# A change to a kernel

A Trainium2 kernel in raw Bass. Each change is traced through the code before it is run; then its result is given, and at the end why.

## The inputs

From the reference program:

~~~python
kernel_name = 'mk_adj_resnorm_d4_adj_r2_50ebd6'
~~~

The reference program's inputs, by name, type and shape:

~~~text
x: float32 [2048, 256]
adj: float32 [2048, 2048]
L0_gnn_t: float32 [1]
L0_gnn_weight: float32 [256, 256]
L2_gnn_Wq: float32 [256, 2048]
L2_gnn_Wk: float32 [256, 2048]
L2_gnn_Wv: float32 [256, 2048]
L2_gnn_Wout: float32 [2048, 256]
L3_gnn_weight: float32 [256, 256]
L3_gnn_bias: float32 [256]
~~~

## The kernel

This version passes the check below. Parts that the changes do not touch are left out, as marked.

~~~python
from contextlib import ExitStack
import concourse.bass as bass
from concourse import mybir
ALU = mybir.AluOpType
ACT = mybir.ActivationFunctionType
AX_X = mybir.AxisListType.X
F32 = mybir.dt.float32
F32R = mybir.dt.float32r
BF16 = mybir.dt.bfloat16
U8 = mybir.dt.uint8
P = 128
BANK = 512
# ... lines 13 to 16 left out
DMA = 16
START = 1
def plain(ap):
    return ap.bitcast(F32)
def graph_layers(nc, x, adj, mix, w0, wq, wk, wv, wout, w3, bias, out):
    N, D = x.shape
    T = N // P
    K = D // P
    H = wq.shape[1] // D
    C = H
    R = N // H
    PAIRS = T // 2
    HALF = N // 2
    GROUPS = N // BANK
    TPB = BANK // P
    assert K == 2 and R == 2 * P and C * R == N and C == PAIRS and 2 * D == BANK
    bias_scratch = nc.dram_tensor("bias_scratch", (N, N), F32, kind="Internal").ap()
# ... lines 34 to 39 stand in the diff
        return scope.enter_context(nc.sbuf_tensor(name, shape, dtype))
    spent, fresh, of_block = [], [], []
    def sem(scope, name):
        made = scope.enter_context(nc.semaphore(name))
        spent.append(made)
        fresh.append(made)
        return made
    def next_block():
        of_block[:] = fresh
        fresh.clear()
        return nc.Block()
    def start(engine, n, of):
        for s in of_block[n::of]:
            engine.sem_inc(s, START)
# ... lines 54 to 64 left out
    def sems(scope, name, n=2):
        return [sem(scope, f"{name}{i}") for i in range(n)]
    with whole:
        ident = sb(whole, "ident", [P, P])
        eps_col = sb(whole, "eps_col", [P, 1])
        masked_col = sb(whole, "masked_col", [P, 1])
        class Projection:
# ... lines 72 to 97 left out
            def transposes(self, pe, i, k, tile):
                pe.wait_ge(self.low_done[k], START + i)
                for kk in range(K):
                    mm = pe.transpose(self.xT_bank[k][:, kk * P:(kk + 1) * P], tile[:, kk * P:(kk + 1) * P], ident[:])
# ... lines 102 to 104 left out
            def high(self, act, i, k):
                act.wait_ge(self.xT_full[k], START + i + 1)
                act.wait_ge(self.y_full[k], START + i)
                act.activation(self.xT_high[k][:], self.turned(k), ACT.Copy).then_inc(self.high_done[k], 1)
            def low(self, dve, i, k):
                dve.wait_ge(self.high_done[k], START + i + 1)
                dve.tensor_tensor(self.xT_low[k][:], self.turned(k), plain(self.xT_high[k][:]),
                                  ALU.subtract).then_inc(self.low_done[k], 1)
            def products(self, pe, i, k):
                pe.wait_ge(self.low_done[k], START + i + 1)
                pe.wait_ge(self.y_read[k], START + self.y_reads * i)
                for kk in range(K):
                    for n, (a, b) in enumerate(((self.xT_high[k], self.w_high), (self.xT_high[k], self.w_low),
                                                (self.xT_low[k], self.w_high))):
                        mm = pe.matmul(self.y_bank[k][:, 0:D], a[:, kk, :], b[:, kk, :], start=(kk == 0 and n == 0),
# ... lines 120 to 130 left out
        class RowProducts:
            def __init__(self, scope, tag, right, o_read):
# ... lines 133 to 135 left out
                self.turn_bank, self.o_bank = (
                    [scope.enter_context(nc.psum_tensor(f"{tag}_{n}_bank{b}", [P, BANK], F32)) for b in range(2)]
# ... lines 138 to 144 left out
            def turns(self, pe, i, k, g, cols):
                b = g % 2
                pe.wait_ge(self.low_done[b], START + self.uses(i, k, g))
                for a in range(TPB):
                    mm = pe.transpose(self.turn_bank[b][:, a * P:(a + 1) * P], cols(a), ident[:])
                mm.then_inc(self.turned[b], 1)
            def bank(self, b):
                return self.turn_bank[b][:].rearrange("p (a n) -> p a n", a=TPB)
            def high(self, act, i, k, g):
                b = g % 2
                act.wait_ge(self.turned[b], START + self.uses(i, k, g) + 1)
                act.activation(self.high_part[b][:], self.bank(b), ACT.Copy).then_inc(self.high_done[b], 1)
            def low(self, dve, i, k, g):
                b = g % 2
                dve.wait_ge(self.high_done[b], START + self.uses(i, k, g) + 1)
                dve.tensor_tensor(self.low_part[b][:], self.bank(b), plain(self.high_part[b][:]),
                                  ALU.subtract).then_inc(self.low_done[b], 1)
# ... lines 162 to 232 left out
        with front:
# ... lines 234 to 252 left out
            with ExitStack() as s1:
                wv_rows = [sb(s1, f"wv_rows{k}", [P, K, D]) for k in range(2)]
                xT_bank, y_bank, wvt_bank = (
                    [s1.enter_context(nc.psum_tensor(f"{n}_bank{k}", [P, BANK], F32)) for k in range(2)]
# ... lines 257 to 266 left out
                with next_block() as block:
# ... lines 268 to 299 left out
                    def _(pe):
                        start(pe, 2, 5)
                        def turn_values(i, k):
                            pe.wait_ge(wv_in[k], START + DMA * (i + 1))
                            pe.wait_ge(wvt_ready[k], START + i)
                            for dk in range(K):
                                for kk in range(K):
                                    mm = pe.transpose(wvt_bank[k][:, dk * D + kk * P:dk * D + (kk + 1) * P],
# ... lines 308 to 371 left out
            with ExitStack() as s2:
# ... lines 373 to 396 left out
                degree = [sb(s2, f"degree{k}", [P, 1]) for k in range(2)]
                inv_degree = [sb(s2, f"inv_degree{k}", [P, 1]) for k in range(2)]
                sum_mark = [sb(s2, f"sum_mark{b}", [P, BANK], BF16) for b in range(2)]
                head_part = sems(s2, "head_part", GROUPS)
                inc_done = sems(s2, "inc_done", GROUPS)
                inc_summed = sems(s2, "inc_summed", GROUPS)
                degree_done = sems(s2, "degree_done")
                inv_degree_done = sems(s2, "inv_degree_done")
                x1_stored = sems(s2, "x1_stored")
                with next_block() as block:
                    @block.sync
                    def _(sp):
                        start(sp, 0, 5)
                        def layer0():
# ... lines 411 to 422 left out
                                        store(i, k, u)
                                        load_next(i, k, u)
# ... lines 425 to 432 stand in the diff
                            sp.wait_ge(zero_sum_done, START + 1)
                            sp.dma_start(zeros_scratch.rearrange("(t p) o -> p t o", p=P), zero_sum[:].rearrange(
                                "p (t o) -> p t o", o=1), allow_slow_non_contiguous=True).then_inc(zeros_stored, DMA)
                        def layer1():
# ... lines 437 to 441 left out
                            def store(i, k):
                                sp.wait_ge(norm1.normed[k], START + i + 1)
                                sp.dma_start(x1_scratch[bass.ds((2 * i + k) * P, P), :], x1_tile[k][:]).then_inc(
# ... lines 445 to 698 left out
        clear_spent()
        late = ExitStack()
# ... lines 701 to 707 stand in the diff
            xT_low = sb(s4, "xT_low", [P, K, R], F32R)
            wo_raw = sb(s4, "wo_raw", [P, K, D])
# ... lines 710 to 720 left out
            kT_high = sb(s4, "kT_high", [P, K, N], F32R)
            kT_low = sb(s4, "kT_low", [P, K, N], F32R)
            vals = sb(s4, "vals", [P, T, 2, D], F32R)
            masked_in = [sb(s4, f"masked_in{b}", [P, N]) for b in range(2)]
            probs = [sb(s4, f"probs{b}", [P, N]) for b in range(2)]
            pT_high = sb(s4, "pT_high", [P, T, P], F32R)
            pT_low = sb(s4, "pT_low", [P, T, P], F32R)
# ... lines 728 to 734 stand in the diff
            least = sb(s4, "least", [P, T])
            least_tmp = sb(s4, "least_tmp", [P, T])
            chunk_max = [sb(s4, f"chunk_max{b}", [P, GROUPS]) for b in range(2)]
# ... lines 738 to 740 left out
            chunk_sum = [sb(s4, f"chunk_sum{b}", [P, GROUPS]) for b in range(2)]
# ... lines 742 to 744 left out
            s_bank, t_bank, o_bank, m_bank = (
                [s4.enter_context(nc.psum_tensor(f"{n}_bank{b}", [P, BANK], F32)) for b in range(2)]
                for n in ("s", "t", "o", "m"))
            total_in = sem(s4, "total_in")
            count_in = sem(s4, "count_in")
            least_done = sem(s4, "least_done")
            x1_in = sem(s4, "x1_in")
            xT_full = sem(s4, "xT_full")
            xT_high_done = sem(s4, "xT_high_done")
            xT_low_done = sem(s4, "xT_low_done")
            wo_in = sem(s4, "wo_in")
            wo_high_done = sem(s4, "wo_high_done")
            wo_low_done = sem(s4, "wo_low_done")
# ... lines 758 to 764 left out
            wq_in = sem(s4, "wq_in")
            wq_high_done = sem(s4, "wq_high_done")
            wq_low_done = sem(s4, "wq_low_done")
            q_full = sem(s4, "q_full")
            q_high_done = sem(s4, "q_high_done")
            q_low_done = sem(s4, "q_low_done")
            bias_in = sems(s4, "bias_in")
            s_full = sems(s4, "s_full")
            s_done = sems(s4, "s_done")
            first_max_done = sem(s4, "first_max_done")
# ... lines 775 to 786 left out
            o_done = sems(s4, "o_done")
            piece_in = sem(s4, "piece_in")
# ... lines 789 to 797 stand in the diff
            half_scale = 0.5 * float(D) ** -0.5
            PAIRS_C = C // 2
            halves = lambda bank: bank[:].rearrange("p (k n) -> p k n", k=K)
            def three_products(pe, dst, left, right, kk_range, cols, last_sem):
                for kk in kk_range:
                    for n, (a, b) in enumerate(((left[0], right[0]), (left[0], right[1]), (left[1], right[0]))):
                        mm = pe.matmul(dst, a[:, kk, cols], b[:, kk, :], start=(kk == 0 and n == 0),
                                       stop=(kk == K - 1 and n == 2))
                return mm
            with next_block() as block:
                @block.sync
                def _(sp):
# ... lines 810 to 823 left out
                    def load_masked(c, use):
                        for b in range(2):
                            sp.wait_ge(neg_done[b], START + use)
                            sp.dma_start(masked_in[b][:], bias_rows[b, bass.ds(c, 1)].rearrange("o r m -> (o r) m")
                                         ).then_inc(bias_in[b], DMA)
# ... lines 829 to 844 left out
                    def head(h, more):
# ... lines 846 to 848 left out
                        with sp.Fori(1, C) as c:
                            load_query_weights(c, h * C + c)
                            load_piece(h, c, h * C + c)
# ... lines 852 to 862 stand in the diff
                @block.tensor
                def _(pe):
                    start(pe, 1, 5)
                    def turn_x(h):
                        pe.wait_ge(x1_in, START + DMA * (h + 1))
                        for kk in range(K):
                            for a in range(2):
                                mm = pe.transpose(m_bank[0][:, kk * R + a * P:kk * R + (a + 1) * P],
                                                  x1_head[:, a, kk * P:(kk + 1) * P], ident[:])
                        mm.then_inc(xT_full, 1)
                    def fold_values(h, jj, k):
# ... lines 874 to 876 left out
                        for a in range(2):
                            mm = three_products(pe, m_bank[0][:, a * D:(a + 1) * D], (wvt_high[k], wvt_low[k]),
                                                (wo_high, wo_low), range(K), slice(a * P, (a + 1) * P), None)
                        mm.then_inc(fold_full[k], 1)
                    def keys(h, jj, k):
# ... lines 882 to 886 left out
                        for dh in range(K):
                            mm = three_products(pe, m_bank[1][:, dh * R:(dh + 1) * R], (wk_high[k], wk_low[k]),
                                                (xT_high, xT_low), range(K), slice(dh * P, (dh + 1) * P), None)
                        mm.then_inc(k_full[k], 1)
                    def values(h, jj, k):
# ... lines 892 to 895 left out
                        for a in range(2):
                            mm = three_products(pe, o_bank[k][:, a * D:(a + 1) * D], (xT_high, xT_low),
                                                (fold_high[k], fold_low[k]), range(K), slice(a * P, (a + 1) * P), None)
                        mm.then_inc(v_full[k], 1)
                    def queries(use):
                        pe.wait_ge(wq_low_done, START + use + 1)
                        for dh in range(K):
                            mm = three_products(pe, m_bank[1][:, dh * R:(dh + 1) * R], (wq_high, wq_low),
                                                (xT_high, xT_low), range(K), slice(dh * P, (dh + 1) * P), None)
                        mm.then_inc(q_full, 1)
                    def scores(b, use, j):
                        bank = j % 2
# ... lines 908 to 910 left out
                        for dh in range(K):
                            for n, (a, kT) in enumerate(((qT_high, kT_high), (qT_high, kT_low), (qT_low, kT_high))):
                                mm = pe.matmul(s_bank[bank][:], a[:, dh, b * P:(b + 1) * P],
# ... lines 914 to 916 left out
                    def turns(b, use, g):
                        pe.wait_ge(exp_done[b], START + GROUPS * use + g + 1)
                        pe.wait_ge(pT_low_done[g % 2], START + 2 * (2 * use + b) + g // 2)
                        for a in range(TPB):
                            at = (g * TPB + a) * P
                            mm = pe.transpose(t_bank[g % 2][:, a * P:(a + 1) * P], probs[b][:, at:at + P], ident[:])
                        mm.then_inc(t_full[g % 2], 1)
                    def weigh(h, b, use, g):
# ... lines 925 to 930 left out
                        for t in range(g * TPB, (g + 1) * TPB):
                            pe.matmul(o_bank[b][:], pT_high[:, t, :], vals[:, t, :, :].rearrange("p s d -> p (s d)"),
                                      start=(t == 0), stop=False)
                            mm = pe.matmul(o_bank[b][:, 0:D], pT_low[:, t, :], vals[:, t, 0, :], start=False,
# ... lines 935 to 951 left out
                    def step(h, b, use, next_queries=False, next_head=False):
# ... lines 953 to 965 left out
                        for g in range(1, GROUPS):
                            weigh(h, b, use, g)
                    def last_step(h, use, next_head):
# ... lines 969 to 972 left out
                        if next_head:
# ... lines 974 to 993 stand in the diff
                            values(h, jj, 0)
# ... lines 995 to 1020 left out
                def _(act):
                    start(act, 2, 5)
                    def split_x(h):
                        act.wait_ge(xT_full, START + h + 1)
                        act.activation(xT_high[:], halves(m_bank[0]), ACT.Copy).then_inc(xT_high_done, 1)
# ... lines 1026 to 1053 left out
                    def evacuate_queries(use):
                        act.wait_ge(q_full, START + use + 1)
                        act.activation(qT_high[:], halves(m_bank[1]), ACT.Copy, scale=half_scale).then_inc(
                            q_high_done, 1)
# ... lines 1058 to 1125 left out
                def _(pool):
                    start(pool, 4, 5)
                    def low(dst, source, high):
                        return pool.tensor_tensor(dst, source, plain(high), ALU.subtract)
# ... lines 1130 to 1132 left out
                    def split_keys_weights(h, jj, k):
                        n = PAIRS_C * h + jj
                        pool.wait_ge(wvt_high_done[k], START + n + 1)
                        low(wvt_low[k][:], wvt_raw[k][:], wvt_high[k][:]).then_inc(wvt_low_done[k], 1)
                        pool.wait_ge(wk_high_done[k], START + n + 1)
                        low(wk_low[k][:], wk_raw[k][:], wk_high[k][:]).then_inc(wk_low_done[k], 1)
                    def split_query_weights(use):
                        pool.wait_ge(wq_high_done, START + use + 1)
                        low(wq_low[:], wq_raw[:], wq_high[:]).then_inc(wq_low_done, 1)
# ... lines 1142 to 1146 left out
                    def pair_piece(use):
                        pool.wait_ge(piece_in, START + DMA * (use + 1))
                        pool.wait_ge(piece_added, START + use)
                        pool.tensor_tensor(piece_sum[:], adj_piece[:, 0, :], adj_piece[:, 1, :], ALU.add).then_inc(
                            piece_paired, 1)
                    def add_piece(c):
                        mine = column_sum[:, bass.ds(c * R, R)]
                        pool.tensor_tensor(mine, mine, piece_sum[:], ALU.add).then_inc(piece_added, 1)
# ... lines 1155 to 1159 left out
                    def head(h, more):
                        with pool.Fori(1, PAIRS_C) as jj:
                            for k in range(2):
                                split_keys_weights(h, jj, k)
                        with pool.Fori(1, C) as c:
# ... lines 1165 to 1171 stand in the diff
                    with pool.Fori(0, H - 1) as h:
                        head(h, True)
                    head(H - 1, False)
                @block.vector
                def _(dve):
                    start(dve, 3, 5)
                    def low(dst, source, high):
                        return dve.tensor_tensor(dst, source, plain(high), ALU.subtract)
                    def split_x(h):
                        dve.wait_ge(xT_high_done, START + h + 1)
                        low(xT_low[:], halves(m_bank[0]), xT_high[:]).then_inc(xT_low_done, 1)
                    def fold_low_part(h, jj, k):
                        dve.wait_ge(fold_high_done[k], START + PAIRS_C * h + jj + 1)
                        low(fold_low[k][:], halves(m_bank[0]), fold_high[k][:]).then_inc(fold_low_done[k], 1)
                    def keys_low_part(h, jj, k):
                        at = bass.ds((2 * jj + k) * R, R)
                        dve.wait_ge(k_high_done[k], START + PAIRS_C * h + jj + 1)
                        low(kT_low[:, :, at], halves(m_bank[1]), kT_high[:, :, at]).then_inc(k_low_done[k], 1)
                    def values_low_part(h, jj, k):
                        at = bass.ds(2 * (2 * jj + k), 2)
                        dve.wait_ge(v_high_done[k], START + PAIRS_C * h + jj + 1)
                        low(vals[:, at, 1, :], halves(o_bank[k]), vals[:, at, 0, :]).then_inc(v_low_done[k], 1)
                    def evacuate_queries(use):
                        dve.wait_ge(q_high_done, START + use + 1)
                        dve.scalar_tensor_tensor(out=qT_low[:], in0=halves(m_bank[1]), scalar=half_scale,
                                                 in1=plain(qT_high[:]), op0=ALU.mult, op1=ALU.subtract).then_inc(
                            q_low_done, 1)
# ... lines 1199 to 1260 left out
                    def step(b, use, c, next_queries=False, next_head=None, finished=None):
# ... lines 1262 to 1264 left out
                        dve.wait_ge(bias_in[1 - b], START + DMA * (use + b + 1))
# ... lines 1266 to 1281 left out
                        if finished is not None:
# ... lines 1283 to 1286 left out
                        if next_queries:
                            evacuate_queries(use + 1)
# ... lines 1289 to 1297 stand in the diff
                        if next_head is not None:
                            keys_low_part(next_head, 0, 0)
                        prob_low(1, use, 3)
                        denominator(1, use, c, lambda j: None)
                        if next_head is not None:
                            fold_low_part(next_head, 0, 1)
                            evacuate_queries(use + 1)
                        add_head(1, use, c)
                    def head(h, next_head):
# ... lines 1307 to 1315 left out
                        dve.wait_ge(bias_in[0], START + DMA * (use + 1))
# ... lines 1317 to 1324 left out
                        dve.tensor_copy(vals[:, T - 2:T, 0, :], halves(o_bank[1])).then_inc(v_high_done[1], 1)
                        values_low_part(h, PAIRS_C - 1, 1)
                        if next_head is not None:
# ... lines 1328 to 1330 left out
                            step(0, h * C + C - 1, C - 1, next_head=next_head)
                            last_step(h * C + C - 1, C - 1, next_head)
                        else:
                            step(0, h * C, 0, next_queries=True)
                            step(1, h * C, 0, finished=0)
                            with dve.Fori(1, C - 1) as c:
                                step(0, h * C + c, c, next_queries=True, finished=c - 1)
# ... lines 1338 to 1345 stand in the diff
                            for b in range(2):
                                await_statistics(b, C - 1)
# ... lines 1348 to 1353 stand in the diff
                        least_done, 1)
                    dve.wait_ge(least_done, START + 2)
# ... lines 1356 to 1366 stand in the diff
        clear_spent()
        PIECES = T // 2
        RING = 4
        with ExitStack() as s5:
# ... lines 1371 to 1378 stand in the diff
                                     for n in ("high", "low"))
            z, stats, mean_var, dev, inv, shift = (
                sb(s5, f"{n}3", [P, TPB, w])
                for n, w in (("z", D), ("stats", 6), ("mean_var", 2), ("dev", 1), ("inv", 1), ("shift", 1)))
# ... lines 1383 to 1391 stand in the diff
            high_done, low_done, used = (sems(s5, f"piece_{n}") for n in ("high_done", "low_done", "used"))
            z_done, stats_done, var_done, dev_done, inv_done, shift_done, normed, out_stored = (
                sem(s5, f"{n}3") for n in ("z_done", "stats_done", "var_done", "dev_done", "inv_done", "shift_done",
                                           "normed", "out_stored"))
            splits = lambda q, p: q * (PIECES // 2) + p // 2
            with next_block() as block:
                @block.sync
                def _(sp):
                    start(sp, 0, 5)
                    proj.load_weight(sp)
                    sp.dma_start(bias_all[:], bias.partition_broadcast(P)).then_inc(bias_in, DMA)
                    adj_tiles = adj.rearrange("(a r c) n -> a r c n", a=2, c=C)
                    def load_piece(q, p):
                        a, c = 2 * p // C, 2 * p % C
                        sp.dma_start(pieces[p % RING][:], adj_tiles[a, :, c:c + 2, bass.ds(q * BANK, BANK)]).then_inc(
                            pieces_in[p % RING], DMA)
                    def reload_piece(q, p):
                        sp.wait_ge(low_done[p % 2], START + splits(q, p) - RING // 2 + 1)
# ... lines 1410 to 1421 stand in the diff
                        for p in range(RING):
                            reload_piece(q + 1, p)
                    for p in range(RING, PIECES):
                        reload_piece(GROUPS - 1, p)
                @block.gpsimd
                def _(pool):
                    start(pool, 1, 5)
                    pool.wait_ge(xb_in, START + DMA)
                    pool.wait_ge(bias_in, START + DMA)
                    for t in range(T):
                        pool.tensor_tensor(xb[:, t, :], xb[:, t, :], bias_all[:], ALU.add).then_inc(biased, 1)
                @block.tensor
                def _(pe):
                    start(pe, 2, 5)
                    def turn(i, k):
                        pe.wait_ge(x2_done[k], START + i + 1)
# ... lines 1438 to 1440 left out
                    pe.wait_ge(proj.w_low_done, START + 1)
# ... lines 1442 to 1446 left out
                    for k in range(2):
                        pe.wait_ge(proj.y_read[k], START + PAIRS)
                    with pe.Fori(0, GROUPS) as q:
                        for p in range(PIECES):
# ... lines 1451 to 1453 left out
                            for a in range(TPB):
                                for e in range(2):
                                    for n, (left, part) in enumerate(((piece_high, 0), (piece_high, 1),
                                                                      (piece_low, 0))):
                                        mm = pe.matmul(
                                            banks[:, bass.ds(q % 2, 1), a, 0:D].rearrange("p o d -> p (o d)"),
                                            left[p % 2][:, e, a * P:(a + 1) * P], scaled[:, 2 * p + e, part, :],
                                            start=(p == 0 and e == 0 and n == 0),
                                            stop=(p == PIECES - 1 and e == 1 and n == 2))
                            mm.then_inc(used[p % 2], 1)
                @block.scalar
                def _(act):
# ... lines 1466 to 1472 stand in the diff
                    def apply_norm(i):
                        t = 2 * i + 1
                        mine = total[:, bass.ds(t, 1), :].rearrange("p o d -> p (o d)")
                        act.activation(mine, mine, ACT.Identity, bias=shift_all[:, bass.ds(t, 1)],
                                       scale=inv_all[:, bass.ds(t, 1)]).then_inc(x2_done[1], 1)
                    act.wait_ge(shift_all_done, START + 1)
                    apply_norm(0)
                    proj.high(act, 0, 0)
                    apply_norm(1)
                    proj.high(act, 0, 1)
                    act.wait_ge(dis_done, START + 1)
                    apply_norm(2)
                    with act.Fori(0, PAIRS - 3) as i:
                        scaled_high(i, 0)
                        proj.high(act, i + 1, 0)
# ... lines 1488 to 1498 stand in the diff
                        act.activation(piece_high[p % 2][:], pieces[p % RING][:], ACT.Copy).then_inc(
                            high_done[p % 2], 1)
                    def norm_root(q):
                        act.wait_ge(var_done, START + TPB * (q + 1))
                        act.activation(dev[:, :, 0], mean_var[:, :, 1], ACT.Sqrt, bias=eps_col[:, 0:1]).then_inc(
                            dev_done, 1)
                    def norm_apply(q):
# ... lines 1506 to 1508 left out
                                           scale=inv[:, a, :]).then_inc(normed, 1)
# ... lines 1510 to 1516 stand in the diff
                            high_part(q, p)
# ... lines 1518 to 1521 left out
                    norm_root(GROUPS - 1)
                    norm_apply(GROUPS - 1)
                    act.wait_ge(out_stored, START + DMA * GROUPS)
                @block.vector
                def _(dve):
                    start(dve, 4, 5)
                    dve.sem_inc(z_done, TPB)
                    dve.wait_ge(dev_all_done, START + 1)
                    dve.reciprocal(inv_all[:], dev_all[:]).then_inc(inv_all_done, 1)
                    dve.wait_ge(inv_all_done, START + 1)
                    dve.scalar_tensor_tensor(out=shift_all[:], in0=mean_var_all[:, :, 0], scalar=-1.0, in1=inv_all[:],
                                             op0=ALU.mult, op1=ALU.mult).then_inc(shift_all_done, 1)
                    dve.wait_ge(shift_all_done, START + 1)
                    def apply_norm(i):
                        t = 2 * i
                        mine = total[:, bass.ds(t, 1), :].rearrange("p o d -> p (o d)")
                        dve.tensor_scalar(mine, mine, inv_all[:, bass.ds(t, 1)], shift_all[:, bass.ds(t, 1)], ALU.mult,
                                          ALU.add).then_inc(x2_done[0], 1)
                    def scaled_low(i, k):
                        t = 2 * i + k
                        proj.y_low(dve, i, k, part_of(scaled, t, 1), part_of(scaled, t, 0), dis[:, bass.ds(t, 1)])
                    apply_norm(0)
                    apply_norm(1)
                    dve.wait_ge(root_done, START + 1)
                    dve.reciprocal(dis[:], root[:]).then_inc(dis_done, 1)
                    proj.split_weight_low(dve)
                    proj.low(dve, 0, 0)
                    proj.low(dve, 0, 1)
                    dve.wait_ge(dis_done, START + 1)
                    apply_norm(2)
                    with dve.Fori(0, PAIRS - 3) as i:
                        scaled_low(i, 0)
                        proj.low(dve, i + 1, 0)
# ... lines 1555 to 1565 stand in the diff
                                          ALU.subtract).then_inc(low_done[p % 2], 1)
                    def residual(q, a):
                        t = TPB * q + a
# ... lines 1569 to 1578 stand in the diff
                    def variance(a):
                        dve.bn_aggr(mean_var[:, a, :], stats[:, a, :]).then_inc(var_done, 1)
                    def scale_and_shift(q):
                        dve.wait_ge(dev_done, START + q + 1)
                        dve.reciprocal(inv[:, :, 0], dev[:, :, 0]).then_inc(inv_done, 1)
# ... lines 1584 to 1590 stand in the diff
                            if 0 < p <= TPB:
                                dve.wait_ge(stats_done, START + TPB * (q - 1) + p)
                            low_part(q, p)
# ... lines 1594 to 1605 left out
                    dve.wait_ge(stats_done, START + TPB * GROUPS)
# ... lines 1607 to 1611 left out
def kernel(**inputs):
# ... lines 1613 to 1618 left out
    for name in _INS:
        a = _np.ascontiguousarray(inputs[name])
        arrays[f"in_{name}_dram"] = a
        args.append(nc.dram_tensor(f"in_{name}_dram", a.shape, _mybir.dt.from_np(a.dtype), kind="ExternalInput").ap())
    for i, (shape, dtype) in enumerate(_OUTS):
        dt = _mybir.dt.from_np(_np.dtype(dtype))
        args.append(nc.dram_tensor(f"out_{i}_dram", shape, dt, kind="ExternalOutput").ap())
# ... lines 1626 to 1629 left out
~~~

## The check

Each version is built for the chip and then run in the instruction-level simulator with its race detector on. The run must end, and the outputs must be finite and agree with the reference within bounds. A version can fail by a data race, a semaphore race, a deadlock, NaN or inf, wrong values, a read of memory that it has not written, or a refusal by the build. The simulator fills memory that was never written with NaN and refuses most reads of bytes that still belong to an earlier tile. The race detector takes semaphore waits and drains, with what follows from them, as order. Queue order serves between TensorE's matmuls and transposes, except in the row-tile case below; on another engine it does not order a compute instruction's write after an earlier compute instruction's read, whatever the distance. It also counts as data races, when nothing orders them, two engines on one PSUM bank and 32-partition quadrant, reads included; two matmuls from different row tiles of one tiling mode into one bank and quadrant; and two Pool instructions in which different Q7 cores both read or both write the same 16 partitions, the cores being counted from each operand's start partition. A wait on an engine's compute instruction covers its earlier compute instructions. Most reads of SBUF or PSUM bytes last written under another tensor's name are refused, padding included.

## Change 1, to the kernel above

~~~diff
--- before.py
+++ after.py
@@ -34,6 +34,7 @@
     wvt_scratch = nc.dram_tensor("wvt_scratch", (C, P, K, D), F32, kind="Internal").ap()
     x1_scratch = nc.dram_tensor("x1_scratch", (N, D), F32, kind="Internal").ap()
     x2_scratch = nc.dram_tensor("x2_scratch", (N, D), F32, kind="Internal").ap()
+    dis_scratch = nc.dram_tensor("dis_scratch", (N, 1), F32, kind="Internal").ap()
     zeros_scratch = nc.dram_tensor("zeros_scratch", (N, 1), F32, kind="Internal").ap()
     whole = ExitStack()
     def sb(scope, name, shape, dtype=F32):
@@ -425,8 +426,6 @@
                             for k in range(2):
                                 for u in range(2):
                                     store(PAIRS - 1, k, u)
-                            for k in range(2):
-                                for u in range(2):
                                     sp.wait_ge(positives_counted[2 * k + u], START + PAIRS)
                                     sp.dma_start(half_rows[k][u][:], adj[k * P:(k + 1) * P, u * HALF:(u + 1) * HALF]
                                                  ).then_inc(half_in[k][u], DMA)
@@ -701,7 +700,7 @@
         whole.enter_context(late)
         total = sb(late, "total", [P, T, D])
         mean_var_all = sb(late, "mean_var_all", [P, T, 2])
-        degree_all = sb(late, "degree_all", [P, 2 * T])
+        degree = sb(late, "degree", [P, T])
         with ExitStack() as s4:
             x1_head = sb(s4, "x1_head", [P, 2, D])
             xT_high = sb(s4, "xT_high", [P, K, R], F32R)
@@ -728,7 +727,6 @@
             column_sum = sb(s4, "column_sum", [P, N])
             adj_piece = sb(s4, "adj_piece", [P, 2, R])
             piece_sum = sb(s4, "piece_sum", [P, R])
-            ones_col = sb(s4, "ones_col", [P, 1])
             stats2 = [sb(s4, f"stats2_{b}", [P, 6]) for b in range(2)]
             mean_var2 = [sb(s4, f"mean_var2_{b}", [P, 2]) for b in range(2)]
             zero_count = sb(s4, "zero_count", [P, T])
@@ -789,9 +787,8 @@
             column_sum_zeroed = sem(s4, "column_sum_zeroed")
             piece_paired = sem(s4, "piece_paired")
             piece_added = sem(s4, "piece_added")
-            ones_done = sem(s4, "ones_done")
-            degree_full = sem(s4, "degree_full")
-            degree_out = sem(s4, "degree_out")
+            sums_turned = sem(s4, "sums_turned")
+            degree_done = sem(s4, "degree_done")
             stats2_done = sems(s4, "stats2_done")
             var2_done = sems(s4, "var2_done")
             var2_kept = sems(s4, "var2_kept")
@@ -852,11 +849,11 @@
                             load_masked(c, h * C + c)
                         if more:
                             load_head(h + 1)
+                    sp.dma_start(zero_count[:].rearrange("p (a c) -> p a c", a=2),
+                                 zeros_scratch.rearrange("(a r c) o -> r a (c o)", a=2, c=C)).then_inc(count_in, DMA)
                     load_head(0)
                     sp.dma_start(total[:].rearrange("p (a c) d -> p a (c d)", a=2),
                                  x1_scratch.rearrange("(a r c) d -> r a (c d)", a=2, c=C)).then_inc(total_in, DMA)
-                    sp.dma_start(zero_count[:].rearrange("p (a c) -> p a c", a=2),
-                                 zeros_scratch.rearrange("(a r c) o -> r a (c o)", a=2, c=C)).then_inc(count_in, DMA)
                     with sp.Fori(0, H - 1) as h:
                         head(h, True)
                     head(H - 1, False)
@@ -974,20 +971,20 @@
                             first_of_head(h + 1, lambda n: parts[n]())
                         else:
                             parts[0]()
-                            degrees()
+                            turn_column_sums()
                             for part in parts[1:]:
                                 part()
-                    def degrees():
+                    def turn_column_sums():
                         permuted = column_sum[:].rearrange("p (a r c) -> p a c r", a=2, c=C)
-                        pe.wait_ge(ones_done, START + 1)
                         pe.wait_ge(piece_added, START + H * C)
-                        for t in range(T):
-                            pe.matmul(m_bank[0][:, t:t + 1], permuted[:, t // C, t % C, :], ones_col[:],
-                                      start=True, stop=True)
-                        for t in range(T):
-                            mm = pe.matmul(m_bank[0][:, T + t:T + t + 1], column_sum[:, t * P:(t + 1) * P],
-                                           ones_col[:], start=True, stop=True)
-                        mm.then_inc(degree_full, 1)
+                        for g in range(GROUPS):
+                            bank = m_bank[g % 2]
+                            if g >= 2:
+                                pe.wait_ge(degree_done, START + g - 1)
+                            for t in range(g * TPB, (g + 1) * TPB):
+                                mm = pe.transpose(bank[:, t % TPB * P:(t % TPB + 1) * P],
+                                                  permuted[:, t // C, t % C, :], ident[:])
+                            mm.then_inc(sums_turned, 1)
                     def head(h, more):
                         with pe.Fori(0, PAIRS_C - 1) as jj:
                             keys(h, jj, 1)
@@ -1165,7 +1162,6 @@
                             query_weights_and_piece(c, h * C + c)
                         if more:
                             split_first_weights(h + 1)
-                    pool.memset(ones_col[:], 1.0).then_inc(ones_done, 1)
                     pool.memset(column_sum[:], 0.0).then_inc(column_sum_zeroed, 1)
                     pool.wait_ge(column_sum_zeroed, START + 1)
                     split_first_weights(0)
@@ -1289,9 +1285,16 @@
                         if next_head is not None:
                             split_x(next_head)
                         add_head(b, use, c)
+                    def add_column_sums(g):
+                        dve.wait_ge(sums_turned, START + g + 1)
+                        dve.tensor_reduce(degree[:, g * TPB:(g + 1) * TPB], m_bank[g % 2][:].rearrange(
+                            "p (t n) -> p t n", t=TPB), AX_X, ALU.add).then_inc(degree_done, 1)
                     def last_step(use, c, next_head):
                         prob_low(1, use, 0)
                         prob_low(1, use, 1)
+                        if next_head is None:
+                            for g in range(GROUPS):
+                                add_column_sums(g)
                         if next_head is not None:
                             fold_low_part(next_head, 0, 0)
                         prob_low(1, use, 2)
@@ -1338,8 +1341,6 @@
                                 step(1, h * C + c, c, finished=c)
                             step(0, h * C + C - 1, C - 1, finished=C - 2)
                             last_step(h * C + C - 1, C - 1, None)
-                            dve.wait_ge(degree_full, START + 1)
-                            dve.tensor_copy(degree_all[:], m_bank[0][:, 0:2 * T]).then_inc(degree_out, 1)
                             for b in range(2):
                                 await_total(b, h * C + C - 1, C - 1)
                                 statistics(b, C - 1)
@@ -1348,6 +1349,11 @@
                                 variance(b)
                             for b in range(2):
                                 keep_variance(b, C - 1)
+                    split_x(0)
+                    fold_low_part(0, 0, 0)
+                    keys_low_part(0, 0, 0)
+                    fold_low_part(0, 0, 1)
+                    evacuate_queries(0)
                     dve.wait_ge(count_in, START + DMA)
                     dve.tensor_scalar(least[:], zero_count[:], 0.0, 0.5 * MASKED, ALU.is_gt, ALU.mult).then_inc(least_done, 1)
                     dve.tensor_scalar(least_tmp[:], zero_count[:], 0.0, NEVER, ALU.is_equal, ALU.mult).then_inc(
@@ -1356,11 +1362,6 @@
                     dve.tensor_tensor(least[:], least[:], least_tmp[:], ALU.add).then_inc(least_done, 1)
                     dve.wait_ge(least_done, START + 3)
                     dve.wait_ge(total_in, START + DMA)
-                    split_x(0)
-                    fold_low_part(0, 0, 0)
-                    keys_low_part(0, 0, 0)
-                    fold_low_part(0, 0, 1)
-                    evacuate_queries(0)
                     with dve.Fori(0, H - 1) as h:
                         head(h, h + 1)
                     head(H - 1, None)
@@ -1371,8 +1372,9 @@
             scaled = sb(s5, "scaled", [P, T, 2, D], F32R)
             xb = sb(s5, "xb", [P, T, D])
             bias_all = sb(s5, "bias_all", [P, D])
-            root = sb(s5, "root", [P, 2 * T])
-            dis = sb(s5, "dis", [P, 2 * T])
+            root = sb(s5, "root", [P, T])
+            dis = sb(s5, "dis", [P, T])
+            dis_plain = sb(s5, "dis_plain", [P, T])
             dev_all, inv_all, shift_all = (sb(s5, f"{n}_all", [P, T]) for n in ("dev", "inv", "shift"))
             pieces = [sb(s5, f"pieces{n}", [P, 2, BANK]) for n in range(RING)]
             piece_high, piece_low = ([sb(s5, f"piece_{n}{b}", [P, 2, BANK], F32R) for b in range(2)]
@@ -1383,9 +1385,9 @@
             banks = s5.enter_context(nc.psum_tensor("banks", [P, 2, TPB, BANK], F32))
             proj = Projection(s5, "p3", [banks[:, 1, k, :] for k in range(2)],
                               [banks[:, 1, 2 + k, :] for k in range(2)], w3, 1)
-            xb_in, bias_in, root_done, dis_done, dev_all_done, inv_all_done, shift_all_done, \
+            xb_in, bias_in, root_done, dis_done, dis_stored, dis_in, dev_all_done, inv_all_done, shift_all_done, \
                 x2_stored, biased = (sem(s5, f"{n}3") for n in (
-                    "xb_in", "bias_in", "root_done", "dis_done", "dev_all_done",
+                    "xb_in", "bias_in", "root_done", "dis_done", "dis_stored", "dis_in", "dev_all_done",
                     "inv_all_done", "shift_all_done", "x2_stored", "biased"))
             x2_done = sems(s5, "x2_done")
             pieces_in = sems(s5, "pieces_in", RING)
@@ -1410,12 +1412,18 @@
                         load_piece(q, p)
                     for p in range(RING):
                         load_piece(0, p)
+                    sp.wait_ge(dis_done, START + 1)
+                    sp.dma_start(dis_scratch.rearrange("(a r c) o -> r a (c o)", a=2, c=C),
+                                 dis[:].rearrange("p (a c) -> p a c", a=2)).then_inc(dis_stored, DMA)
                     for k in range(2):
                         sp.wait_ge(x2_done[k], START + PAIRS)
                     sp.dma_start(x2_scratch.rearrange("(a r c) d -> r a (c d)", a=2, c=C),
                                  total[:].rearrange("p (a c) d -> p a (c d)", a=2)).then_inc(x2_stored, DMA)
                     sp.wait_ge(x2_stored, START + DMA)
                     sp.dma_start(xb[:], x2_scratch.rearrange("(t p) d -> p t d", p=P)).then_inc(xb_in, DMA)
+                    sp.wait_ge(dis_stored, START + DMA)
+                    sp.dma_start(dis_plain[:].rearrange("p (t o) -> p t o", o=1), dis_scratch.rearrange(
+                        "(t p) o -> p t o", p=P), allow_slow_non_contiguous=True).then_inc(dis_in, DMA)
                     with sp.Fori(0, GROUPS - 1) as q:
                         for p in range(RING, PIECES):
                             reload_piece(q, p)
@@ -1466,7 +1474,7 @@
                     start(act, 3, 5)
                     act.activation(dev_all[:], mean_var_all[:, :, 1], ACT.Sqrt, bias=eps_col[:, 0:1]).then_inc(
                         dev_all_done, 1)
-                    act.activation(root[:], degree_all[:], ACT.Sqrt).then_inc(root_done, 1)
+                    act.activation(root[:], degree[:], ACT.Sqrt).then_inc(root_done, 1)
                     proj.split_weight_high(act)
                     def scaled_high(i, k):
                         proj.y_high(act, i, k, part_of(scaled, 2 * i + k, 0), dis[:, bass.ds(2 * i + k, 1)])
@@ -1488,11 +1496,6 @@
                         scaled_high(i, 1)
                         proj.high(act, i + 1, 1)
                         apply_norm(i + 3)
-                    for i in range(PAIRS - 3, PAIRS):
-                        for k in range(2):
-                            scaled_high(i, k)
-                            if i + 1 < PAIRS:
-                                proj.high(act, i + 1, k)
                     def high_part(q, p):
                         act.wait_ge(pieces_in[p % RING], START + DMA * (q * (PIECES // RING) + p // RING + 1))
                         act.wait_ge(used[p % 2], START + splits(q, p))
@@ -1510,7 +1513,14 @@
                         act.wait_ge(normed, START + TPB * (q + 1))
                         act.dma_start(out[bass.ds(q * BANK, BANK), :].rearrange("(a p) d -> p a d", p=P),
                                       z[:]).then_inc(out_stored, DMA)
-                    for p in range(PIECES):
+                    for i in range(PAIRS - 3, PAIRS):
+                        for k in range(2):
+                            scaled_high(i, k)
+                            if i + 1 < PAIRS:
+                                proj.high(act, i + 1, k)
+                        if i < PAIRS - 1:
+                            high_part(0, i - (PAIRS - 3))
+                    for p in range(2, PIECES):
                         high_part(0, p)
                     with act.Fori(1, GROUPS) as q:
                         for p in range(PIECES):
@@ -1555,11 +1565,6 @@
                         scaled_low(i, 1)
                         proj.low(dve, i + 1, 1)
                         apply_norm(i + 3)
-                    for i in range(PAIRS - 3, PAIRS):
-                        for k in range(2):
-                            scaled_low(i, k)
-                            if i + 1 < PAIRS:
-                                proj.low(dve, i + 1, k)
                     def low_part(q, p):
                         dve.wait_ge(high_done[p % 2], START + splits(q, p) + 1)
                         dve.tensor_tensor(piece_low[p % 2][:], pieces[p % RING][:], plain(piece_high[p % 2][:]),
@@ -1569,10 +1574,11 @@
                         if a == 0:
                             dve.wait_ge(used[1], START + splits(q, PIECES))
                             dve.wait_ge(biased, START + TPB * (q + 1))
+                            dve.wait_ge(dis_in, START + DMA)
                             dve.wait_ge(out_stored, START + DMA * q)
                         dve.scalar_tensor_tensor(
                             out=z[:, a, :], in0=banks[:, bass.ds(q % 2, 1), a, 0:D].rearrange("p o d -> p (o d)"),
-                            scalar=dis[:, bass.ds(T + t, 1)], in1=xb[:, bass.ds(t, 1), :].rearrange("p o d -> p (o d)"),
+                            scalar=dis_plain[:, bass.ds(t, 1)], in1=xb[:, bass.ds(t, 1), :].rearrange("p o d -> p (o d)"),
                             op0=ALU.mult, op1=ALU.add).then_inc(z_done, 1)
                         dve.wait_ge(z_done, START + TPB * (q + 1) + a + 1)
                         dve.bn_stats(stats[:, a, :], z[:, a, :]).then_inc(stats_done, 1)
@@ -1584,7 +1590,14 @@
                         dve.wait_ge(inv_done, START + q + 1)
                         dve.scalar_tensor_tensor(out=shift[:, :, 0], in0=mean_var[:, :, 0], scalar=-1.0,
                                                  in1=inv[:, :, 0], op0=ALU.mult, op1=ALU.mult).then_inc(shift_done, 1)
-                    for p in range(PIECES):
+                    for i in range(PAIRS - 3, PAIRS):
+                        for k in range(2):
+                            scaled_low(i, k)
+                            if i + 1 < PAIRS:
+                                proj.low(dve, i + 1, k)
+                        if i < PAIRS - 1:
+                            low_part(0, i - (PAIRS - 3))
+                    for p in range(2, PIECES):
                         low_part(0, p)
                     with dve.Fori(1, GROUPS) as q:
                         for p in range(PIECES):
~~~

### Trace

1. Hunks in order.
- New DRAM `dis_scratch`.
- SP layer 0 tail: two k/u loops merged, touching `half_rows`, `half_in`, `positives_counted`.
- `degree_all [P,2T]` becomes `degree [P,T]` in `late`; `ones_col` goes.
- Semaphores `ones_done`, `degree_full`, `degree_out` go; `sums_turned`, `degree_done` come.
- The `zero_count` DMA moves ahead of `load_head(0)`.
- PE `degrees()` becomes `turn_column_sums()`, using both `m_bank`s. The Pool memset of `ones_col` goes.
- DVE gets `add_column_sums(g)` in `last_step` and loses the `degree_full` copy. Its first-of-head work moves before the `least` work.
- Last block: `root` and `dis` shrink; `dis_plain`, `dis_stored`, `dis_in` come with an SP round trip through DRAM. ACT and DVE put pieces 0 and 1 inside the last three projection pairs. `residual` reads `dis_plain`.

2. Layer 0 tail. Does the reload of `half_rows[0][0]` overtake a reader? It still follows `sp.wait_ge(positives_counted[2 * k + u], START + PAIRS)` and its own `store(PAIRS - 1, k, u)`. The steady loop has the order `store(i, k, u)`, `load_next(i, k, u)`. What was lost is only the waits inside the other three stores, which concern other k,u. The bodies of `store` and of the counting are left out. Could the new wait block a later store? Counting (0,0) would have to need store (0,1), and nothing printed shows that.

3. Names. `degree` and `degree_done` were Python names in s2 too, as lists with tensors `degree0`, `degree1` and semaphores `degree_done0`, `degree_done1`. That block is emitted before the names are rebound, and the new strings "degree" and "degree_done" differ from them. All printed uses of `ones_col`, `degree_all` and `degree_full` are removed.

4. Geometry. The clauses of the assert give D=256, R=256, N=256C, T=2C, TPB=4. Take C=8: N=2048, T=16, GROUPS=4. `permuted[:, t // C, t % C, :]` takes columns a*1024 + r*8 + c for r=0..127, a [128,128] operand with a free step of 8. Precedence in `t % TPB * P` gives (t%4)*128: t=0 gives 0:128, t=7 gives 384:512, all inside one bank. Output and input are both F32 and `ident` is F32. The output holds at partition r, column p, the value column_sum[p, a*1024+r*8+c]. The DVE reduction over n sums over p, so degree[r,t] is the column sum of node (a r c), the layout in which `total` is loaded. The reduce has one PSUM input and an SBUF F32 output [P,4]. Legal and numerically right.

5. Handshake on `m_bank`. PE g=0 writes bank 0, giving `sums_turned` START+1; g=1 writes bank 1, giving START+2. g=2 waits `degree_done` at START+1, met by the DVE reduce of g=0, the reader of bank 0. g=3 waits START+2, the reduce of g=1. DVE waits START+g+1 each time. So no PE write meets a DVE read of the same bank. Two extra DVE increments at g=2,3 go unwaited inside the block, as no wait on that semaphore follows.

6. Are both banks free when g=0 and g=1 begin? Bank 0 was last a fold result; its last DVE reader is `fold_low_part(H-1, ..., 1)`, whose product PE must have (`fold_low`) before `values(h, jj, 1)`. Bank 1 last held queries for the last use. `evacuate_queries` on DVE waits `q_high_done`, so `q_low_done` covers both ACT and DVE reads, and scores read `qT_low`. The scores' wait is in left-out lines, but `queries(use)` itself waits only `wq_low_done` before overwriting bank 1, so PE has to have that order from the scores. No later query is made in the last step. Bank 1 is free.

7. Deadlock between PE and DVE in the last step? PE order: `parts[0]()`, turns of sums g=0..3, then the other parts. g=2 needs the DVE's first reduce, which follows `prob_low(1, use, 0)` and `prob_low(1, use, 1)`. These need `turns(1,use,0)` and `turns(1,use,1)` issued before `turn_column_sums`. Lines 969-972 and the start of `parts` are left out. With a next head, DVE runs the same two `prob_low` calls before `fold_low_part(next_head, 0, 0)` while PE interleaves parts with `first_of_head`, which suggests both turns are early. It cannot be closed entirely on printed lines, yet nothing printed contradicts it. The Pool side: `piece_added` at START+H*C needs no PE step after this point.

8. Moved DVE start. `split_x(0)` to `evacuate_queries(0)` need only PE and ACT products from `load_head(0)`. The `least` chain still waits START+2 and START+3, and `total_in` is still waited before `head`. The earlier `zero_count` DMA reads `zeros_scratch`, written in an earlier block under the same name; its place relative to `load_head` carries no dependency. `count_in` is still waited before `least`.

9. Last block, `dis`. ACT reads `degree` at the head of the block, written in the previous block; `mean_var_all` is read there the same way, so the block boundary must order it. Block internals are not shown. `root` [P,16] from `degree` [P,16], `dis` likewise. `scaled_high` indexes 2i+k, at most 15: in range. SP waits `dis_done` START+1 (DVE reciprocal, which needs `root_done` only), stores, and later waits `dis_stored` START+16 before reading the DRAM back. The Trainium skill's DMA page says DMAs on one queue are not ordered and asks for such a wait, and it is present. DVE waits `dis_in` START+16 at a==0 before reading `dis_plain`. `dis_plain[p,t]` is dis of row t*128+p, matching `t = TPB * q + a` and `xb`. The store pattern mirrors the `zero_count` load.

10. Does SP's new wait close a cycle? The ring loads precede it. `dis_done` needs ACT's second instruction and DVE's early part, neither of which waits for a later SP DMA. The x2 wait follows as before, and `dis_in` is issued ahead of the reload loop. No cycle.

11. Interleaved pieces, PAIRS=8. ACT: i=5 does pair 5, high(6,k), then `high_part(0, 0)`; i=6 does `high_part(0, 1)`; i=7 none; then p=2..7. DVE has the same shape, with `low_part(0,0)` after `proj.low(6,1)`. `low_part(0,0)` waits `high_done[0]` START+1; ACT reaches it after `proj.high(6,1)`, which needs the PE transposes of pair 6, which need `low_done[1]` START+6, that is `proj.low(5,1)`, already earlier on DVE. `used[p % 2]` is waited at START for p=0,1. PE begins pieces only after `proj.y_read` START+PAIRS, as before. Each p is done once; the counts in `splits` hold.

12. Semaphore starts. `of_block[n::5]` reshuffles which engine gives START. Could DVE's own increments stand in for a missing START on `degree_done`? By then DVE has waited on chains through PE, ACT, Pool and SP, each of which ran `start` first. `dis_stored` and `dis_in` have one DMA each and exact waits at 17. `biased` comes after `xb_in`, itself after both `x2_done` chains, which include PE.

13. Weighing: no fault found. The riskiest new access is the PE rewrite of `m_bank[0]` at g=2, closed by `pe.wait_ge(degree_done, START + g - 1)`. The residual doubt is the hidden `parts` order, which would show as a deadlock. The forecast is that the version will pass.

Verdict before the run: it passes the check (chance of passing: 87 in 100).

### Result

The version failed with a semaphore race.

~~~text
SemaphoreRace: PE (I-6296) waits for semaphore $167 x2_done0 >= 2, which can be met by Pool (I-6262) (incremented it to 1), DVE (I-6973) (incremented it to 2) and also by DVE (I-6973) (incremented it to 2), DVE (I-6974) (incremented it to 3): on hardware the wait may pass after either.
~~~

## Trying a fix

PE's wait for `x2_done0` at 2 is `turn(0, 0)`, `START + i + 1`. It should count one START and the increment of DVE's `apply_norm(0)` (I-6973). START now comes from Pool (I-6262), and nothing orders it before DVE's second increment, `apply_norm(1)` (I-6974), which has no wait in front of it. If Pool is late, the two DVE increments alone make 2. `start` deals out `of_block[n::5]` by creation order. The change creates `dis_stored` and `dis_in` ahead of `x2_done`, shifting it by two: from DVE's share, n = 4, to Pool's, n = 1. DVE's own START precedes both norms. The repair must give that share back. Creating the two new semaphores last does so, and also restores the share of every other semaphore of this block.

~~~diff
--- before.py
+++ after.py
@@ -1386,7 +1386,7 @@
             proj = Projection(s5, "p3", [banks[:, 1, k, :] for k in range(2)],
                               [banks[:, 1, 2 + k, :] for k in range(2)], w3, 1)
-            xb_in, bias_in, root_done, dis_done, dis_stored, dis_in, dev_all_done, inv_all_done, shift_all_done, \
+            xb_in, bias_in, root_done, dis_done, dev_all_done, inv_all_done, shift_all_done, \
                 x2_stored, biased = (sem(s5, f"{n}3") for n in (
-                    "xb_in", "bias_in", "root_done", "dis_done", "dis_stored", "dis_in", "dev_all_done",
+                    "xb_in", "bias_in", "root_done", "dis_done", "dev_all_done",
                     "inv_all_done", "shift_all_done", "x2_stored", "biased"))
             x2_done = sems(s5, "x2_done")
@@ -1396,4 +1396,5 @@
                 sem(s5, f"{n}3") for n in ("z_done", "stats_done", "var_done", "dev_done", "inv_done", "shift_done",
                                            "normed", "out_stored"))
+            dis_stored, dis_in = (sem(s5, f"{n}3") for n in ("dis_stored", "dis_in"))
             splits = lambda q, p: q * (PIECES // 2) + p // 2
             with next_block() as block:
~~~

`x2_done0` gets its START from DVE again, ahead of both norms, and the older semaphores return to the shares of the passing kernel. `dis_stored` and `dis_in` have one DMA each and are awaited at 17, which needs START and all 16, whoever starts them. No semaphore is added. The remaining risk is a second fault that the first hid in the interleaved pieces, or wrong values from the column-sum turns; the failed run had already got past the shares of the preceding block, which also moved by one. Chance of passing: 88 in 100.

The patched version passed the check.

The pass bears out the cause. Creating `dis_stored` and `dis_in` last cures the fault with a real order, DVE's own queue, and gives up nothing of the change; it was not run on a chip. The deal still goes by list position. The try's "must give that share back" is too strict: ACT as dealer would be ordered as well, since DVE waits before both norms for ACT's increment of `dev_all_done`, which follows ACT's whole `start` loop. The forecast's "shares of the preceding block, which also moved by one" is too wide: of the semaphores kept there, only `stats2_done`, `var2_done` and `var2_kept`, created behind the replaced three, moved.

## Why change 1 failed

The rule is settled from the tools' source: an increment that a wait did not count, and that is large enough to replace one it counted, is safe only if ordered after the wait or after the increments it counted. In the passing kernel, DVE's own queue put START before `apply_norm`.

On a chip (not run) a late START only lowers the count. Either set includes I-6973, so tile 0 is ready when PE passes: only the checker objects.

The trace in hindsight. Step 12 went wrong. It saw that `of_block[n::5]` "reshuffles which engine gives START", then tested only new semaphores (`degree_done`, `dis_stored`, `dis_in`) and `biased`. It never counted the other old ones behind the insertion. Its "each of which ran `start` first" is sound for `degree_done`, because a wait on an engine's later work covers that engine's whole `start` loop. It does not carry over to `x2_done0`: before `apply_norm(0)` the printed DVE code waits on no work of Pool, only on a START that Pool deals, that of `dev_all_done`. A wait covers only what precedes the increment it needs, and in Pool's loop that START stands before the one of `x2_done0`.

The printed tuple fixes the offsets: seven names from `dis_stored` to `biased` stand before `x2_done0`, five of them from `dev_all_done` on. The absolute residue depends on how many semaphores `Projection` makes, but trying each of the five dealers for `x2_done0` would have exposed Pool as unsafe. The patched version needs no such trial, since the old semaphores of the last block keep the dealers of the passing kernel.

Step 9 said that the `dis` reciprocal "needs `root_done` only", although DVE's queue puts the waits on `dev_all_done`, `inv_all_done` and `shift_all_done` before it; it did not ask who deals their STARTs. Step 13's "no fault found" rests on step 12.

To carry over. Where start counts are dealt to engines by list position, adding or removing a semaphore requires recounting the dealer of every later one. For each, check that the dealer's increment, not merely an earlier one in its `start` loop, is ordered before the increments that could replace it. An increment ordered after the wait cannot replace it, and a wait that needs every increment ever made, as those at 17 do, leaves none to replace it.
